# A change to a kernel

A Trainium2 kernel in raw Bass. Each change is traced through the code before it is run; then its result is given, and at the end why.

## The inputs

From the reference program:

~~~python
kernel_name = 'mk_prb_d1_jaxref_r8_938b06'
~~~

The reference program's inputs, by name, type and shape:

~~~text
L0_attn_x: float32 [16, 256, 128]
L0_attn_ln1_w: float32 [128]
L0_attn_ln1_b: float32 [128]
L0_attn_Wqk: float32 [32, 128]
L0_attn_bqk: float32 [32]
L0_attn_Wv: float32 [256, 128]
L0_attn_bv: float32 [256]
L0_attn_Wg: float32 [256, 128]
L0_attn_bg: float32 [256]
L0_attn_Wo: float32 [128, 256]
L0_attn_bo: float32 [128]
L0_attn_ln2_w: float32 [128]
L0_attn_ln2_b: float32 [128]
L0_attn_gamma: float32 [4, 32]
L0_attn_beta: float32 [4, 32]
L0_attn_pos_emb: float32 [65]
L0_ffn_W_r: float32 [128, 128]
L0_ffn_W_k: float32 [128, 128]
L0_ffn_W_v: float32 [128, 128]
L0_ffn_mu_r: float32 [128]
L0_ffn_mu_k: float32 [128]
~~~

## The kernel

This version passes the check below. Parts that the changes do not touch are left out, as marked.

~~~python
from contextlib import ExitStack
import concourse.bass as bass
from concourse import mybir
# ... lines 4 to 9 stand in the diff
D = 128
QK = 32
E = 256
EC = E // P
GROUP = 64
UNIT = 512
NB = UNIT // SEQ
NT = UNIT // P
MAX_REL = 32
EPS = 1e-5
W_QK, W_V, W_G, W_O, W_R, W_K, W_F = 0, 64, 320, 576, 832, 960, 1088
W_ALL = 1216
V_LN1W, V_LN1B, V_MUR, V_MUK, V_BG, V_BQK, V_HEADS = 0, 1, 2, 3, 4, 6, 7
V_ALL = 11
C_ID, C_ROPE, C_HEADEYE, C_MASK, C_SEL, C_SPLIT = 0, 128, 384, 416, 544, 672
C_ALL = 675
def block_kernel(nc, x, weights, vectors, bv, bo, ln2_w, ln2_b, pos_emb, consts, out):
    tokens = x.shape[0] * x.shape[1]
    units = tokens // UNIT
    assert x.shape[1] == SEQ and tokens % UNIT == 0 and units % 2 == 0 and units >= 4
    x_units = x.rearrange("(u b) (t p) d -> u p (b t) d", b=NB, p=P)
    out_units = out.rearrange("(u b) (t p) d -> u p (b t) d", b=NB, p=P)
    scratch = nc.dram_tensor("bias_rows", (GROUP, P), F32, kind="Internal").ap()
    with ExitStack() as ctx:
        def sb(name, shape, dt=F32):
            return ctx.enter_context(nc.sbuf_tensor(name, shape, dt))
        def sem(name):
            return ctx.enter_context(nc.semaphore(name))
        w = sb("w", [P, W_ALL])
        vec = sb("vec", [P, V_ALL])
        cst = sb("cst", [P, C_ALL])
        brow = sb("brow", [P, E + D])
        bhi = sb("bhi", [P, E + D], BF16)
        bmid = sb("bmid", [P, E + D], BF16)
        brest = sb("brest", [P, E + D])
        brest2 = sb("brest2", [P, E + D])
        bsum = sb("bsum", [P, E + D])
        bsum2 = sb("bsum2", [P, E + D])
        bv3 = sb("bv3", [P, 2, E], BF16)
        bo3 = sb("bo3", [P, NT, D], BF16)
        ones = sb("ones", [P, P], BF16)
        ln2w = sb("ln2w", [P, D])
        ln2b = sb("ln2b", [P, D])
        pos = sb("pos", [2 * MAX_REL + 1, 1])
        posb = sb("posb", [2 * MAX_REL + 1, GROUP])
# ... lines 55 to 77 stand in the diff
        kr = sb("kr", [P, UNIT])
        kact = sb("kact", [P, UNIT])
        rt = sb("rt", [P, UNIT])
        ffn = sb("ffn", [P, UNIT])
        xb = sb("xb", [P, NT, D])
# ... lines 83 to 96 stand in the diff
        mv2 = sb("mv2", [P, NT, 2])
        var3 = sb("var3", [P, NT])
        rstd3 = sb("rstd3", [P, NT])
        o1 = sb("o1", [P, NT, D])
        Y = sb("Y", [P, NT, D])
# ... lines 102 to 113 stand in the diff
        biasrow_stored, bias_loaded = sem("biasrow_stored"), sem("bias_loaded")
# ... lines 115 to 151 stand in the diff
        def _(sp):
# ... lines 153 to 169 stand in the diff
                sp.dma_start(out_units[u], Y[:]).then_inc(y_stored, 16)
            slot(0, 0, True)
            with sp.Fori(0, units // 2 - 2) as j:
                slot(j, 1, True)
                slot(j + 1, 0, True)
            slot(units // 2 - 2, 1, True)
            slot(units // 2 - 1, 0, False)
            slot(units // 2 - 1, 1, False)
            sp.wait_ge(y_stored, 16 * units)
# ... lines 179 to 402 stand in the diff
            act.dma_start(vec[:], vectors).then_inc(vec_loaded, 16)
            act.dma_start(pos[:], pos_emb.unsqueeze(1)).then_inc(pos_loaded, 16)
            act.dma_start(brow[:, 0:E], bv.unsqueeze(0).to_broadcast([P, E])).then_inc(brow_loaded, 16)
            act.dma_start(brow[:, E:E + D], bo.unsqueeze(0).to_broadcast([P, D])).then_inc(brow_loaded, 16)
            act.dma_start(ln2w[:], ln2_w.unsqueeze(0).to_broadcast([P, D])).then_inc(ln2_loaded, 16)
# ... lines 408 to 419 stand in the diff
                               ACT.Identity).then_inc(xnT_ready, 1)
            def silu_qk(n):
# ... lines 422 to 458 stand in the diff
                act.activation(kr[:], p_k, ACT.Relu).then_inc(kr_ready, 1)
                act.wait_ge(r_done, u + 1)
# ... lines 461 to 546 stand in the diff
                if later(u):
                    pe.wait_ge(o1_ready, NT * u)
                for t in range(NT):
                    last = pe.matmul(p_r[:, tile(t)], xr[:].rearrange("p b n -> p (b n)")[:, tile(t)],
                                     w[:, W_R:W_R + D], start=True, stop=True)
# ... lines 552 to 564 stand in the diff
                        pe.matmul(p_att[:, c, tile(t)], v[:, t, c * P:(c + 1) * P], a2[:, t, :],
                                  start=(t == 0), stop=False, skip_group_check=True)
                pe.wait_ge(kact_ready, u + 1)
                for t in range(NT):
                    last = pe.matmul(p_ffn[:, tile(t)], kact[:, tile(t)], wf[:],
                                     start=True, stop=True)
# ... lines 571 to 594 stand in the diff
                          start=True, stop=False, skip_group_check=True)
                pe.wait_ge(gated_ready, EC * (u + 1))
                for t in range(NT):
                    for c in range(EC):
                        last = pe.matmul(p_o[:, tile(t)], gated[:, c, tile(t)],
                                         w[:, W_O + c * D:W_O + (c + 1) * D], start=False,
                                         stop=(c == EC - 1), skip_group_check=True)
                last.then_inc(o_done, 1)
                if more:
                    rotary_heads(u + 1)
                    project_values(u + 1)
            pipeline(pe, first, slot)
def constants():
    import numpy as np
    half = QK // 2
    c = np.zeros((P, C_ALL), np.float32)
    c[:, C_ID:C_ID + P] = np.eye(P)
    inv = np.float32(10000.0) ** (-np.arange(half, dtype=np.float32) / np.float32(half))
    angle = np.arange(SEQ, dtype=np.float32)[None, :] * inv.astype(np.float32)[:, None]
    cos, sin = np.cos(angle.astype(np.float64)), np.sin(angle.astype(np.float64))
    table = np.concatenate([cos, cos, -sin, sin])
    c[:, C_ROPE:C_ROPE + SEQ] = np.concatenate([table, table])
    c[:, C_HEADEYE:C_HEADEYE + QK] = np.tile(np.eye(QK), (4, 1))
    block = np.arange(P) // GROUP
    c[:, C_MASK:C_MASK + P] = np.where(block[:, None] == block[None, :], 0.0, -3e38)
    away = np.minimum(np.abs(np.arange(P) - (GROUP - 1)), MAX_REL)
    c[:, C_SEL:C_SEL + P] = np.arange(P)[:, None] == away[None, :]
    c[0:3, C_SPLIT:C_SPLIT + 3] = np.eye(3)
    return c
def kernel(L0_attn_x, L0_attn_ln1_w, L0_attn_ln1_b, L0_attn_Wqk, L0_attn_bqk, L0_attn_Wv, L0_attn_bv,
           L0_attn_Wg, L0_attn_bg, L0_attn_Wo, L0_attn_bo, L0_attn_ln2_w, L0_attn_ln2_b, L0_attn_gamma,
           L0_attn_beta, L0_attn_pos_emb, L0_ffn_W_r, L0_ffn_W_k, L0_ffn_W_v, L0_ffn_mu_r, L0_ffn_mu_k):
    import numpy as np
    import concourse.bacc as bacc
    from concourse.bass_utils import run_bass_kernel_spmd
    x = np.ascontiguousarray(L0_attn_x)
    half = QK // 2
    swap = np.r_[half:QK, 0:half]
    wo = np.asarray(L0_attn_Wo).T
# ... lines 634 to 637 left out
    vectors[:, V_LN1W] = L0_attn_ln1_w
    vectors[:, V_LN1B] = L0_attn_ln1_b
    vectors[:, V_MUR] = L0_ffn_mu_r
    vectors[:, V_MUK] = L0_ffn_mu_k
    vectors[:, V_BG:V_BG + EC] = np.asarray(L0_attn_bg).reshape(EC, P).T
    bqk, gamma, beta = np.asarray(L0_attn_bqk), np.asarray(L0_attn_gamma), np.asarray(L0_attn_beta)
    vectors[0:2 * QK, V_BQK] = np.concatenate([bqk, bqk[swap]])
# ... lines 645 to 658 left out
~~~

## The check

Each version is built for the chip and then run in the instruction-level simulator with its race detector on. The run must end, and the outputs must be finite and agree with the reference within bounds. A version can fail by a data race, a semaphore race, a deadlock, NaN or inf, wrong values, a read of memory that it has not written, or a refusal by the build. The simulator fills memory that was never written with NaN and refuses most reads of bytes that still belong to an earlier tile.

## Change 1, to the kernel above

~~~diff
--- before.py
+++ after.py
@@ -4,6 +4,7 @@
 ALU = mybir.AluOpType
 ACT = mybir.ActivationFunctionType
 F32 = mybir.dt.float32
+F32R = mybir.dt.float32r
 BF16 = mybir.dt.bfloat16
 P = 128
 SEQ = 256
@@ -55,23 +56,24 @@
         biasrow = sb("biasrow", [GROUP, P])
         bias = sb("bias", [P, P])
         heads = sb("heads", [P, 4 * QK])
-        mhalf = sb("mhalf", [P, NT])
-        eps = sb("eps", [P, NT])
+        mhalf = sb("mhalf", [P, 2, NT])
         wf = sb("wf", [P, D])
+        wn = sb("wn", [P, W_O])
+        whi = sb("whi", [P, W_O], F32R)
+        wlo = sb("wlo", [P, W_O], F32R)
+        ln1b_wide = sb("ln1b_wide", [P, P])
+        pbias = sb("pbias", [P, EC + 1])
         X = [sb(f"X{p}", [P, NT, D]) for p in range(2)]
         st = sb("st", [P, NT, 6])
         mv = sb("mv", [P, NT, 2])
-        var1 = sb("var1", [P, NT])
-        rstd1 = sb("rstd1", [P, NT])
-        var2a = sb("var2a", [P, NT])
-        var2b = sb("var2b", [P, NT])
-        var2 = sb("var2", [P, NT])
-        rstd12a = sb("rstd12a", [P, NT])
-        rstd12 = sb("rstd12", [P, NT])
+        var = sb("var", [P, 2, NT])
+        rstd = sb("rstd", [P, 2, NT])
+        shift1 = sb("shift1", [P, NT])
         xn = sb("xn", [P, NT, D])
         xa = sb("xa", [P, NT, D])
         xnT = sb("xnT", [P, NB, SEQ + 1])
-        xaT = sb("xaT", [P, UNIT])
+        xhi = sb("xhi", [P, UNIT], F32R)
+        xlo = sb("xlo", [P, UNIT], F32R)
         step = sb("step", [P, NB, SEQ])
         xr = sb("xr", [P, NB, SEQ])
         xk = sb("xk", [P, NB, SEQ])
@@ -83,14 +85,13 @@
         rest = sb("rest", [P, UNIT])
         s = sb("s", [2 * QK, UNIT])
         Z = sb("Z", [P, NB, SEQ])
-        q = sb("q", [2 * QK, UNIT])
+        hd = sb("hd", [P, UNIT])
         k = sb("k", [QK, UNIT])
         lk = sb("lk", [P, NT, QK])
         v = sb("v", [P, NT, E])
         g = [sb(f"g{p}", [P, EC, UNIT]) for p in range(2)]
         a1 = sb("a1", [P, NT, P])
         a2 = sb("a2", [P, NT, P])
-        kvT = sb("kvT", [P, NB * EC, QK])
         kv = sb("kv", [2 * QK, NB, E])
         gated = sb("gated", [P, EC, UNIT])
         st2 = sb("st2", [P, NT, 6])
@@ -102,12 +103,13 @@
         ps = ctx.enter_context(nc.psum_tensor("ps", [P, 8, 512], F32))
         ident = cst[:, C_ID:C_ID + P]
         rope = cst[:, C_ROPE:C_ROPE + SEQ]
-        p_lk = p_kvT = p_qk = ps[:, 0, :]
-        p_heads = p_k = p_kv = ps[:, 1, :]
+        p_lk = p_kv = p_qk = ps[:, 0, :]
+        p_heads = p_k = ps[:, 1, :]
         p_r = p_o = ps[:, 2, :]
         p_att = p_v = ps[:, 3:5, :]
         p_scores = p_ffn = ps[:, 5, :]
         p_xn, p_xa = ps[:, 6, :], ps[:, 7, :]
+        p_posrow = ps[0:GROUP, 3, 0:P]
         p_g = ps[:, 6:8, :]
         w_loaded, vec_loaded, cst_loaded = sem("w_loaded"), sem("vec_loaded"), sem("cst_loaded")
         brow_loaded, ln2_loaded, pos_loaded = sem("brow_loaded"), sem("ln2_loaded"), sem("pos_loaded")
@@ -115,37 +117,39 @@
         x_loaded = [sem(f"x_loaded{p}") for p in range(2)]
         y_stored = sem("y_stored")
         setup_dve, setup_pe, setup_pool = sem("setup_dve"), sem("setup_pe"), sem("setup_pool")
-        split_step = sem("split_step")
-        stats_ready, aggr_ready = sem("stats_ready"), sem("aggr_ready")
-        pool_small = sem("pool_small")
-        rstd1_ready, rstd3_ready = sem("rstd1_ready"), sem("rstd3_ready")
-        xn_ready, xT_done = sem("xn_ready"), sem("xT_done")
-        xaT_ready, xnT_ready = sem("xaT_ready"), sem("xnT_ready")
+        split_step, posrow_ready = sem("split_step"), sem("posrow_ready")
+        w_split, pbias_done, pbias_ready = sem("w_split"), sem("pbias_done"), sem("pbias_ready")
+        stats_ready, aggr_ready, var_ready = sem("stats_ready"), sem("aggr_ready"), sem("var_ready")
+        rstd_ready, shift1_ready = sem("rstd_ready"), sem("shift1_ready")
+        xa_ready, xn_ready, xT_done = sem("xa_ready"), sem("xn_ready"), sem("xT_done")
+        xhi_ready, xlo_ready, xnT_ready = sem("xhi_ready"), sem("xlo_ready"), sem("xnT_ready")
         step_ready, mix_ready = sem("step_ready"), sem("mix_ready")
         qk_done, s_ready, Z_ready = sem("qk_done"), sem("s_ready"), sem("Z_ready")
         heads_done, lk_done = sem("heads_done"), sem("lk_done")
-        q_ready, lk_ready = sem("q_ready"), sem("lk_ready")
+        heads_ready, lk_ready = sem("heads_ready"), sem("lk_ready")
         g_done, g_ready, v_done, v_ready = sem("g_done"), sem("g_ready"), sem("v_done"), sem("v_ready")
         scores_done, a1_ready, a2_ready = sem("scores_done"), sem("a1_ready"), sem("a2_ready")
         k_done, kr_ready, kact_ready = sem("k_done"), sem("kr_ready"), sem("kact_ready")
         r_done, rt_ready = sem("r_done"), sem("rt_ready")
         ffnv_done, ffn_ready, xb_ready, rest_ready = (
             sem("ffnv_done"), sem("ffn_ready"), sem("xb_ready"), sem("rest_ready"))
-        kvT_done, kvT_ready, kv_done, kv_ready = (
-            sem("kvT_done"), sem("kvT_ready"), sem("kv_done"), sem("kv_ready"))
+        kv_done, kv_ready = sem("kv_done"), sem("kv_ready")
         att_done, gated_ready, o_done = sem("att_done"), sem("gated_ready"), sem("o_done")
-        stats3_ready, aggr3_ready, o1_ready, y_ready = (
-            sem("stats3_ready"), sem("aggr3_ready"), sem("o1_ready"), sem("y_ready"))
+        stats3_ready, aggr3_ready, var3_ready, rstd3_ready, o1_ready, y_ready = (
+            sem("stats3_ready"), sem("aggr3_ready"), sem("var3_ready"), sem("rstd3_ready"),
+            sem("o1_ready"), sem("y_ready"))
         block = ctx.enter_context(nc.Block())
         def later(u):
             return not isinstance(u, int) or u > 0
-        def pipeline(eng, first, slot):
+        def pipeline(eng, first, slot, last=None):
             first()
             slot(0, 0, True)
             with eng.Fori(0, units // 2 - 1) as j:
                 slot(j, 1, True)
                 slot(j + 1, 0, True)
             slot(units // 2 - 1, 1, False)
+            if last:
+                last()
         def following(i, p):
             return (i, 1) if p == 0 else (i + 1, 0)
         @block.sync
@@ -153,17 +157,19 @@
             sp.dma_start(X[0][:], x_units[0]).then_inc(x_loaded[0], 16)
             sp.dma_start(w[:], weights).then_inc(w_loaded, 16)
             sp.dma_start(X[1][:], x_units[1]).then_inc(x_loaded[1], 16)
-            sp.wait_ge(setup_dve, 2)
+            sp.wait_ge(posrow_ready, 1)
             sp.dma_start(scratch, biasrow[:]).then_inc(biasrow_stored, 16)
             sp.wait_ge(biasrow_stored, 16)
             skewed = bass.AP(scratch.tensor, GROUP - 1, [[P - 1, GROUP], [1, GROUP]])
-            sp.wait_ge(setup_dve, 3)
+            sp.wait_ge(posrow_ready, 2)
             for h in range(P // GROUP):
                 at = slice(h * GROUP, (h + 1) * GROUP)
                 sp.dma_start(bias[at, at], skewed).then_inc(bias_loaded, 16)
             def slot(i, p, load):
                 u = i * 2 + p
                 if load:
+                    sp.wait_ge(xa_ready, u + 1)
+                    sp.wait_ge(xn_ready, u + 1)
                     sp.wait_ge(xb_ready, u + 1)
                     sp.dma_start(X[p][:], x_units[u + 2]).then_inc(x_loaded[p], 16)
                 sp.wait_ge(y_ready, NT * (u + 1))
@@ -179,224 +185,258 @@
         @block.gpsimd
         def _(pool):
             pool.memset(mhalf[:], -0.5).then_inc(setup_pool, 1)
-            pool.memset(eps[:], EPS).then_inc(setup_pool, 1)
             pool.memset(ones[:], 1.0).then_inc(setup_pool, 1)
             for b in range(NB):
                 pool.memset(xnT[:, b, 0:1], 0.0).then_inc(setup_pool, 1)
-            pool.wait_ge(setup_pool, 3 + NB)
+            pool.wait_ge(setup_pool, 2 + NB)
             pool.wait_ge(cst_loaded, 16)
-            def rstds(i, p, n):
-                base = n * 5
-                pool.wait_ge(aggr_ready, NT * (n + 1))
-                pool.tensor_tensor(var1[:], mv[:, :, 1], eps[:], ALU.add).then_inc(pool_small, 1)
-                pool.wait_ge(pool_small, base + 1)
-                if later(n):
+            def rstds(n):
+                pool.wait_ge(var_ready, 2 * (n + 1))
+                if later(n):
+                    pool.wait_ge(xa_ready, n)
                     pool.wait_ge(xn_ready, n)
-                pool.tensor_tensor(rstd1[:], var1[:], mhalf[:], ALU.pow).then_inc(pool_small, 1)
-                pool.wait_ge(pool_small, base + 2)
-                pool.tensor_tensor(var2a[:], rstd1[:], rstd1[:], ALU.mult).then_inc(pool_small, 1)
-                pool.wait_ge(pool_small, base + 3)
-                pool.tensor_tensor(var2b[:], var2a[:], mv[:, :, 1], ALU.mult).then_inc(pool_small, 1)
-                pool.wait_ge(pool_small, base + 4)
-                pool.tensor_tensor(var2[:], var2b[:], eps[:], ALU.add).then_inc(pool_small, 1)
-                pool.wait_ge(pool_small, base + 5)
-                pool.tensor_tensor(rstd12a[:], var2[:], mhalf[:], ALU.pow).then_inc(rstd1_ready, 1)
-                pool.wait_ge(rstd1_ready, 2 * n + 1)
-                pool.tensor_tensor(rstd12[:], rstd12a[:], rstd1[:], ALU.mult).then_inc(rstd1_ready, 1)
-            def rotate(n):
-                pool.wait_ge(s_ready, n + 1)
-                if later(n):
-                    pool.wait_ge(lk_done, n)
+                pool.tensor_tensor(rstd[:], var[:], mhalf[:], ALU.pow).then_inc(rstd_ready, 1)
+            def first():
+                rstds(0)
+            def slot(i, p, more):
+                u = i * 2 + p
+                pool.wait_ge(xnT_ready, u + 1)
+                if later(u):
+                    pool.wait_ge(mix_ready, 2 * u)
+                pool.tensor_tensor(step[:], xnT[:, :, 1:SEQ + 1], xnT[:, :, 0:SEQ],
+                                   ALU.subtract).then_inc(step_ready, 1)
+                if more:
+                    rstds(u + 1)
+                pool.wait_ge(s_ready, u + 1)
+                if later(u):
+                    pool.wait_ge(heads_done, u)
                 pool.tensor_tensor(Z[0:2 * QK, :, :], s[:].rearrange("p (b n) -> p b n", b=NB),
                                    rope[0:2 * QK, :].unsqueeze(1).to_broadcast([2 * QK, NB, SEQ]),
                                    ALU.mult).then_inc(Z_ready, 1)
-            def shift(n):
-                pool.wait_ge(xnT_ready, n + 1)
-                if later(n):
-                    pool.wait_ge(mix_ready, 2 * n)
-                pool.tensor_tensor(step[:], xnT[:, :, 1:SEQ + 1], xnT[:, :, 0:SEQ],
-                                   ALU.subtract).then_inc(step_ready, 1)
-            def first():
-                rstds(0, 0, 0)
-                rotate(0)
-                shift(0)
-            def slot(i, p, more):
-                u = i * 2 + p
-                if more:
-                    rstds(i, p, u + 1)
-                pool.wait_ge(kr_ready, u + 1)
-                if later(u):
-                    pool.wait_ge(ffnv_done, u)
-                pool.tensor_tensor(kact[:], kr[:], kr[:], ALU.mult).then_inc(kact_ready, 1)
                 pool.wait_ge(ln2_loaded, 32)
                 pool.wait_ge(x_loaded[p], 16 * (i + 1))
                 if later(u):
                     pool.wait_ge(rest_ready, u)
                 pool.tensor_tensor(xb[:], X[p][:], ln2b[:].unsqueeze(1).to_broadcast([P, NT, D]),
                                    ALU.add).then_inc(xb_ready, 1)
+                if later(u):
+                    rstd3s(u - 1)
+                pool.wait_ge(kr_ready, u + 1)
+                if later(u):
+                    pool.wait_ge(ffnv_done, u)
+                pool.tensor_tensor(kact[:], kr[:], kr[:], ALU.mult).then_inc(kact_ready, 1)
                 pool.wait_ge(ffn_ready, u + 1)
                 pool.wait_ge(xb_ready, u + 1)
                 if later(u):
                     pool.wait_ge(y_ready, NT * u)
                 pool.tensor_tensor(rest[:], ffn[:], xb[:].rearrange("p t d -> p (t d)"),
                                    ALU.add).then_inc(rest_ready, 1)
-                if more:
-                    rotate(u + 1)
-                    shift(u + 1)
-                pool.wait_ge(aggr3_ready, NT * (u + 1))
-                pool.tensor_tensor(var3[:], mv2[:, :, 1], eps[:], ALU.add).then_inc(rstd3_ready, 1)
-                pool.wait_ge(rstd3_ready, 2 * u + 1)
-                if later(u):
-                    pool.wait_ge(y_ready, NT * u)
-                pool.tensor_tensor(rstd3[:], var3[:], mhalf[:], ALU.pow).then_inc(rstd3_ready, 1)
-            pipeline(pool, first, slot)
+            def rstd3s(n):
+                pool.wait_ge(var3_ready, n + 1)
+                if later(n):
+                    pool.wait_ge(y_ready, NT * n)
+                pool.tensor_tensor(rstd3[:], var3[:], mhalf[:, 0, :], ALU.pow).then_inc(rstd3_ready, 1)
+            def last():
+                rstd3s(units - 1)
+            pipeline(pool, first, slot, last)
         @block.vector
         def _(dve):
             def put(ins, n):
                 ins.then_inc(split_step, 1)
                 dve.wait_ge(split_step, n)
-            def biases():
+            def split_weights():
+                dve.wait_ge(w_loaded, 16)
+                dve.tensor_scalar(wn[:], w[:, 0:W_O], vec[:, V_LN1W:V_LN1W + 1], None, ALU.mult
+                                  ).then_inc(w_split, 1)
+                dve.wait_ge(w_split, 1)
+                dve.tensor_copy(whi[:], wn[:]).then_inc(w_split, 1)
+                dve.wait_ge(w_split, 2)
+                dve.tensor_tensor(wlo[:], wn[:], whi[:].bitcast(F32), ALU.subtract
+                                  ).then_inc(w_split, 1)
+            def column_biases():
+                dve.wait_ge(pbias_done, 1)
+                dve.tensor_tensor(pbias[:], vec[:, V_BG:V_BG + EC + 1], p_scores[:, E:E + EC + 1],
+                                  ALU.add).then_inc(pbias_ready, 1)
+            def row_biases():
                 dve.wait_ge(brow_loaded, 32)
-                put(dve.tensor_copy(bhi[:], brow[:]), 1)
-                put(dve.tensor_tensor(brest[:], brow[:], bhi[:], ALU.subtract), 2)
-                put(dve.tensor_copy(bmid[:], brest[:]), 3)
-                put(dve.tensor_tensor(brest2[:], brest[:], bmid[:], ALU.subtract), 4)
+                put(dve.tensor_tensor(brow[:, 0:E], brow[:, 0:E], p_scores[:, 0:E], ALU.add), 1)
+                put(dve.tensor_copy(bhi[:], brow[:]), 2)
+                put(dve.tensor_tensor(brest[:], brow[:], bhi[:], ALU.subtract), 3)
+                put(dve.tensor_copy(bmid[:], brest[:]), 4)
+                put(dve.tensor_tensor(brest2[:], brest[:], bmid[:], ALU.subtract), 5)
                 split = cst[:, C_SPLIT:C_SPLIT + 3]
-                put(dve.tensor_scalar(bsum[:], bhi[:], split[:, 0:1], None, ALU.mult), 5)
+                put(dve.tensor_scalar(bsum[:], bhi[:], split[:, 0:1], None, ALU.mult), 6)
                 put(dve.scalar_tensor_tensor(out=bsum2[:], in0=bmid[:], scalar=split[:, 1:2],
-                                             in1=bsum[:], op0=ALU.mult, op1=ALU.add), 6)
+                                             in1=bsum[:], op0=ALU.mult, op1=ALU.add), 7)
                 put(dve.scalar_tensor_tensor(out=bsum[:], in0=brest2[:], scalar=split[:, 2:3],
-                                             in1=bsum2[:], op0=ALU.mult, op1=ALU.add), 7)
+                                             in1=bsum2[:], op0=ALU.mult, op1=ALU.add), 8)
                 dve.tensor_copy(bv3[:], bsum[:, 0:E].unsqueeze(1).to_broadcast([P, 2, E])
                                 ).then_inc(setup_dve, 1)
-                dve.wait_ge(w_loaded, 16)
-                dve.tensor_scalar(wf[:], w[:, W_F:W_F + D], 0.5, None, ALU.mult).then_inc(setup_dve, 1)
                 dve.tensor_copy(bo3[:], bsum[:, E:E + D].unsqueeze(1).to_broadcast([P, NT, D])
                                 ).then_inc(setup_dve, 1)
+                dve.tensor_scalar(wf[:], w[:, W_F:W_F + D], 0.5, None, ALU.mult).then_inc(setup_dve, 1)
             def head_matrix():
-                dve.wait_ge(cst_loaded, 16)
-                dve.wait_ge(vec_loaded, 16)
                 for h in range(4):
                     dve.tensor_scalar(heads[:, h * QK:(h + 1) * QK], cst[:, C_HEADEYE:C_HEADEYE + QK],
                                       vec[:, V_HEADS + h:V_HEADS + h + 1], None, ALU.mult
                                       ).then_inc(setup_dve, 1)
                 for b in range(NB):
                     dve.tensor_copy(Z[2 * QK:P, b, :], rope[2 * QK:P, :]).then_inc(setup_dve, 1)
-            def position_bias():
+            def wide_columns():
+                dve.wait_ge(cst_loaded, 16)
+                dve.wait_ge(vec_loaded, 16)
+                dve.tensor_scalar(ln1b_wide[:], cst[:, C_ID:C_ID + P], 0.0,
+                                  vec[:, V_LN1B:V_LN1B + 1], ALU.mult, ALU.add).then_inc(setup_dve, 1)
                 dve.wait_ge(pos_loaded, 16)
                 dve.tensor_scalar(posb[:], cst[0:2 * MAX_REL + 1, C_ID:C_ID + GROUP], 0.0,
                                   pos[:, 0:1], ALU.mult, ALU.add).then_inc(setup_dve, 1)
+            def position_bias():
                 dve.wait_ge(setup_pe, 1)
-                dve.tensor_copy(biasrow[:], p_scores[0:GROUP, 0:P]).then_inc(setup_dve, 1)
-                dve.tensor_copy(bias[:], cst[:, C_MASK:C_MASK + P]).then_inc(setup_dve, 1)
+                dve.tensor_copy(biasrow[:], p_posrow).then_inc(posrow_ready, 1)
+                dve.tensor_copy(bias[:], cst[:, C_MASK:C_MASK + P]).then_inc(posrow_ready, 1)
             def stats(i, p, n):
                 dve.wait_ge(x_loaded[p], 16 * (i + 1))
                 for t in range(NT):
                     dve.bn_stats(st[:, t, :], X[p][:, t, :]).then_inc(stats_ready, 1)
-            def aggregate():
+            def variances(n):
                 for t in range(NT):
                     dve.bn_aggr(mv[:, t, :], st[:, t, :]).then_inc(aggr_ready, 1)
-            def norm(p, n):
-                dve.wait_ge(rstd1_ready, 2 * (n + 1))
+                dve.wait_ge(aggr_ready, NT * (n + 1))
+                dve.tensor_scalar(var[:, 0, :], mv[:, :, 1], EPS, None, ALU.add
+                                  ).then_inc(var_ready, 1)
+                dve.tensor_scalar(var[:, 1, :], mv[:, :, 1], 1.0 + EPS, EPS * EPS, ALU.mult, ALU.add
+                                  ).then_inc(var_ready, 1)
+            def shift(n):
+                dve.wait_ge(rstd_ready, n + 1)
+                if later(n):
+                    dve.wait_ge(xn_ready, n)
+                dve.scalar_tensor_tensor(out=shift1[:], in0=mv[:, :, 0], scalar=-1.0,
+                                         in1=rstd[:, 0, :], op0=ALU.mult, op1=ALU.mult
+                                         ).then_inc(shift1_ready, 1)
+            def norm_twice(p, n):
+                dve.wait_ge(rstd_ready, n + 1)
                 if later(n):
                     dve.wait_ge(xT_done, n)
                 for t in range(NT):
-                    dve.tensor_scalar(xa[:, t, :], X[p][:, t, :], mv[:, t, 0:1], rstd12[:, t:t + 1],
-                                      ALU.subtract, ALU.mult)
-                for t in range(NT):
-                    last = dve.tensor_scalar(xn[:, t, :], X[p][:, t, :], mv[:, t, 0:1],
-                                             rstd1[:, t:t + 1], ALU.subtract, ALU.mult)
-                last.then_inc(xn_ready, 1)
-            def mix(n):
-                dve.wait_ge(step_ready, n + 1)
-                if later(n):
-                    dve.wait_ge(r_done, n)
-                for dst, mu in ((xk, V_MUK), (xr, V_MUR)):
-                    dve.scalar_tensor_tensor(out=dst[:], in0=step[:], scalar=vec[:, mu:mu + 1],
-                                             in1=xnT[:, :, 0:SEQ], op0=ALU.mult, op1=ALU.add
-                                             ).then_inc(mix_ready, 1)
+                    last = dve.tensor_scalar(xa[:, t, :], X[p][:, t, :], mv[:, t, 0:1],
+                                             rstd[:, 1, t:t + 1], ALU.subtract, ALU.mult)
+                last.then_inc(xa_ready, 1)
+            def low_part(n):
+                dve.wait_ge(xhi_ready, n + 1)
+                if later(n):
+                    dve.wait_ge(v_done, 2 * n)
+                dve.tensor_tensor(xlo[:], p_xa, xhi[:].bitcast(F32), ALU.subtract
+                                  ).then_inc(xlo_ready, 1)
+            def mix(dst, mu):
+                dve.scalar_tensor_tensor(out=dst[:], in0=step[:], scalar=vec[:, mu:mu + 1],
+                                         in1=xnT[:, :, 0:SEQ], op0=ALU.mult, op1=ALU.add
+                                         ).then_inc(mix_ready, 1)
             def linear_keys(n):
                 dve.wait_ge(lk_done, n + 1)
                 if later(n):
-                    dve.wait_ge(kvT_done, n)
+                    dve.wait_ge(kv_done, n)
                 dve.tensor_copy(lk[:].rearrange("p t d -> p (t d)"), p_lk[:, 0:NT * QK]
                                 ).then_inc(lk_ready, 1)
+            def gate(p, n):
+                for c in range(EC):
+                    dve.wait_ge(g_ready, EC * n + c + 1)
+                    if later(n):
+                        dve.wait_ge(o_done, n)
+                    dve.wait_ge(att_done, EC * n + c + 1)
+                    dve.tensor_tensor(gated[:, c, :], p_att[:, c, :], g[p][:, c, :], ALU.mult
+                                      ).then_inc(gated_ready, 1)
+            def out_norm(n):
+                dve.wait_ge(o_done, n + 1)
+                for t in range(NT):
+                    dve.bn_stats(st2[:, t, :], p_o[:, t * D:(t + 1) * D]).then_inc(stats3_ready, 1)
+            def out_variances(n):
+                for t in range(NT):
+                    dve.bn_aggr(mv2[:, t, :], st2[:, t, :]).then_inc(aggr3_ready, 1)
+                dve.wait_ge(aggr3_ready, NT * (n + 1))
+                dve.tensor_scalar(var3[:], mv2[:, :, 1], EPS, None, ALU.add).then_inc(var3_ready, 1)
+                for t in range(NT):
+                    dve.scalar_tensor_tensor(out=o1[:, t, :], in0=p_o[:, t * D:(t + 1) * D],
+                                             scalar=mv2[:, t, 0:1], in1=ln2w[:],
+                                             op0=ALU.subtract, op1=ALU.mult).then_inc(o1_ready, 1)
+            def output(n):
+                dve.wait_ge(o1_ready, NT * (n + 1))
+                dve.wait_ge(rest_ready, n + 1)
+                if later(n):
+                    dve.wait_ge(y_stored, 16 * n)
+                dve.wait_ge(rstd3_ready, n + 1)
+                for t in range(NT):
+                    dve.scalar_tensor_tensor(out=Y[:, t, :], in0=o1[:, t, :],
+                                             scalar=rstd3[:, t:t + 1], in1=rest[:, t * D:(t + 1) * D],
+                                             op0=ALU.mult, op1=ALU.add).then_inc(y_ready, 1)
             def first():
                 stats(0, 0, 0)
                 dve.wait_ge(stats_ready, NT)
-                aggregate()
+                variances(0)
+                wide_columns()
+                norm_twice(0, 0)
+                shift(0)
+                split_weights()
+                column_biases()
+                low_part(0)
+                head_matrix()
                 position_bias()
-                head_matrix()
-                biases()
-                norm(0, 0)
-                mix(0)
-                linear_keys(0)
+                row_biases()
             def slot(i, p, more):
                 u = i * 2 + p
                 if more:
                     ni, np_ = following(i, p)
                     stats(ni, np_, u + 1)
+                if later(u):
+                    gate(1 - p, u - 1)
                 if more:
                     dve.wait_ge(stats_ready, NT * (u + 2))
+                if later(u):
+                    dve.wait_ge(r_done, u)
+                dve.wait_ge(step_ready, u + 1)
+                mix(xk, V_MUK)
+                if more:
+                    variances(u + 1)
+                if later(u):
+                    dve.wait_ge(ln2_loaded, 32)
+                    out_norm(u - 1)
+                    dve.wait_ge(stats3_ready, NT * u)
+                mix(xr, V_MUR)
+                if later(u):
+                    out_variances(u - 1)
+                if more:
+                    shift(u + 1)
                 dve.wait_ge(bias_loaded, 32)
                 dve.wait_ge(scores_done, u + 1)
                 dve.scalar_tensor_tensor(out=a1[:], in0=p_scores.rearrange("p (t j) -> p t j", t=NT),
                                          scalar=1.0 / GROUP,
                                          in1=bias[:].unsqueeze(1).to_broadcast([P, NT, P]),
                                          op0=ALU.mult, op1=ALU.add).then_inc(a1_ready, 1)
-                if more:
-                    aggregate()
+                linear_keys(u)
+                if later(u):
+                    dve.wait_ge(att_done, EC * u)
                 dve.wait_ge(a1_ready, u + 1)
-                if later(u):
-                    dve.wait_ge(att_done, 2 * u)
                 dve.scalar_tensor_tensor(out=a2[:], in0=a1[:], scalar=0.0, in1=a1[:],
                                          op0=ALU.max, op1=ALU.mult).then_inc(a2_ready, 1)
-                if more:
-                    norm(np_, u + 1)
-                dve.wait_ge(kvT_done, u + 1)
-                if later(u):
-                    dve.wait_ge(kv_done, u)
-                dve.tensor_copy(kvT[:].rearrange("p c d -> p (c d)"), p_kvT[:, 0:NB * EC * QK]
-                                ).then_inc(kvT_ready, 1)
+                if later(u):
+                    output(u - 1)
+                if more:
+                    norm_twice(np_, u + 1)
+                dve.wait_ge(rt_ready, u + 1)
+                if later(u):
+                    dve.wait_ge(rest_ready, u)
                 dve.wait_ge(ffnv_done, u + 1)
-                dve.wait_ge(rt_ready, u + 1)
-                if later(u):
-                    dve.wait_ge(rest_ready, u)
                 dve.scalar_tensor_tensor(out=ffn[:], in0=rt[:], scalar=1.0, in1=p_ffn,
                                          op0=ALU.add, op1=ALU.mult).then_inc(ffn_ready, 1)
-                for c in range(EC):
-                    dve.wait_ge(att_done, 2 * u + c + 1)
-                    dve.wait_ge(g_ready, EC * u + c + 1)
-                    if later(u):
-                        dve.wait_ge(o_done, u)
-                    dve.tensor_tensor(gated[:, c, :], p_att[:, c, :], g[p][:, c, :], ALU.mult
-                                      ).then_inc(gated_ready, 1)
-                if more:
-                    mix(u + 1)
-                dve.wait_ge(o_done, u + 1)
-                for t in range(NT):
-                    dve.bn_stats(st2[:, t, :], p_o[:, t * D:(t + 1) * D]).then_inc(stats3_ready, 1)
-                dve.wait_ge(stats3_ready, NT * (u + 1))
-                if more:
-                    linear_keys(u + 1)
-                for t in range(NT):
-                    dve.bn_aggr(mv2[:, t, :], st2[:, t, :]).then_inc(aggr3_ready, 1)
-                dve.wait_ge(ln2_loaded, 32)
-                dve.wait_ge(aggr3_ready, NT * (u + 1))
-                for t in range(NT):
-                    dve.scalar_tensor_tensor(out=o1[:, t, :], in0=p_o[:, t * D:(t + 1) * D],
-                                             scalar=mv2[:, t, 0:1], in1=ln2w[:],
-                                             op0=ALU.subtract, op1=ALU.mult).then_inc(o1_ready, 1)
-                dve.wait_ge(rstd3_ready, 2 * (u + 1))
-                dve.wait_ge(rest_ready, u + 1)
-                if later(u):
-                    dve.wait_ge(y_stored, 16 * u)
-                for t in range(NT):
-                    dve.wait_ge(o1_ready, NT * u + t + 1)
-                    dve.scalar_tensor_tensor(out=Y[:, t, :], in0=o1[:, t, :],
-                                             scalar=rstd3[:, t:t + 1], in1=rest[:, t * D:(t + 1) * D],
-                                             op0=ALU.mult, op1=ALU.add).then_inc(y_ready, 1)
-            pipeline(dve, first, slot)
+                if more:
+                    low_part(u + 1)
+            def last():
+                n = units - 1
+                gate(n % 2, n)
+                out_norm(n)
+                dve.wait_ge(stats3_ready, NT * units)
+                out_variances(n)
+                output(n)
+            pipeline(dve, first, slot, last)
         @block.scalar
         def _(act):
             act.dma_start(cst[:], consts).then_inc(cst_loaded, 16)
@@ -408,12 +448,19 @@
             act.dma_start(ln2b[:], ln2_b.unsqueeze(0).to_broadcast([P, D])).then_inc(ln2_loaded, 16)
             def column(c, rows=P):
                 return vec[0:rows, c:c + 1]
+            def norm(p, n):
+                act.wait_ge(shift1_ready, n + 1)
+                if later(n):
+                    act.wait_ge(xT_done, n)
+                for t in range(NT):
+                    last = act.activation(xn[:, t, :], X[p][:, t, :], ACT.Identity,
+                                          bias=shift1[:, t:t + 1], scale=rstd[:, 0, t:t + 1])
+                last.then_inc(xn_ready, 1)
             def transposed(n):
+                if later(n):
+                    act.wait_ge(v_done, 2 * n)
                 act.wait_ge(xT_done, n + 1)
-                if later(n):
-                    act.wait_ge(v_done, n)
-                act.activation(xaT[:], p_xa, ACT.Identity, bias=column(V_LN1B), scale=column(V_LN1W)
-                               ).then_inc(xaT_ready, 1)
+                act.activation(xhi[:], p_xa, ACT.Identity).then_inc(xhi_ready, 1)
                 if later(n):
                     act.wait_ge(mix_ready, 2 * n)
                 act.activation(xnT[:, :, 1:SEQ + 1], p_xn.rearrange("p (b n) -> p b n", b=NB),
@@ -422,37 +469,42 @@
                 act.wait_ge(qk_done, n + 1)
                 if later(n):
                     act.wait_ge(Z_ready, n)
-                act.activation(s[:], p_qk[0:2 * QK, :], ACT.Silu, bias=column(V_BQK, 2 * QK)
+                act.activation(s[:], p_qk[0:2 * QK, :], ACT.Silu, bias=pbias[0:2 * QK, EC:EC + 1]
                                ).then_inc(s_ready, 1)
             def silu_gate(p, n):
                 for c in range(EC):
                     act.wait_ge(g_done, EC * n + c + 1)
                     if c == 0 and later(n) and later(n - 1):
                         act.wait_ge(gated_ready, EC * (n - 1))
-                    act.activation(g[p][:, c, :], p_g[:, c, :], ACT.Silu, bias=column(V_BG + c)
+                    act.activation(g[p][:, c, :], p_g[:, c, :], ACT.Silu, bias=pbias[:, c:c + 1]
                                    ).then_inc(g_ready, 1)
-            def queries_keys(n):
+            def move_heads(n):
                 act.wait_ge(heads_done, n + 1)
                 if later(n):
-                    act.wait_ge(att_done, 2 * n)
-                act.activation(k[:], p_heads[2 * QK:3 * QK, :], ACT.Identity).then_inc(q_ready, 1)
-                act.activation(q[:], p_heads[0:2 * QK, :], ACT.Identity).then_inc(q_ready, 1)
+                    act.wait_ge(att_done, EC * n)
+                act.activation(hd[:], p_heads, ACT.Identity).then_inc(heads_ready, 1)
+                act.activation(k[:], p_heads[2 * QK:3 * QK, :], ACT.Identity).then_inc(heads_ready, 1)
             def silu_values(n):
                 for h in range(2):
-                    act.wait_ge(v_done, n + 1)
+                    act.wait_ge(v_done, 2 * n + h + 1)
                     if later(n):
                         act.wait_ge(att_done, 2 * n)
                     act.activation(v[:, 2 * h:2 * h + 2, :].rearrange("p t e -> p (t e)"),
                                    p_v[:, h, :], ACT.Silu).then_inc(v_ready, 1)
             def first():
-                act.wait_ge(vec_loaded, 16)
+                norm(0, 0)
                 transposed(0)
+                act.wait_ge(pbias_ready, 1)
                 silu_qk(0)
                 silu_gate(0, 0)
-                queries_keys(0)
+                move_heads(0)
                 silu_values(0)
             def slot(i, p, more):
                 u = i * 2 + p
+                if more:
+                    ni, np_ = following(i, p)
+                    act.wait_ge(x_loaded[np_], 16 * (ni + 1))
+                    norm(np_, u + 1)
                 act.wait_ge(k_done, u + 1)
                 if later(u):
                     act.wait_ge(kact_ready, u)
@@ -461,86 +513,107 @@
                 if later(u):
                     act.wait_ge(ffn_ready, u)
                 act.activation(rt[:], p_r, ACT.Tanh, scale=0.5).then_inc(rt_ready, 1)
+                act.wait_ge(kv_done, u + 1)
+                if later(u):
+                    act.wait_ge(att_done, EC * u)
+                for b in range(NB):
+                    act.activation(kv[QK:2 * QK, b, :], p_kv[b * QK:(b + 1) * QK, 0:E],
+                                   ACT.Identity, scale=1.0 / SEQ).then_inc(kv_ready, 1)
                 if more:
                     transposed(u + 1)
-                act.wait_ge(kv_done, u + 1)
-                if later(u):
-                    act.wait_ge(att_done, 2 * u)
-                act.activation(kv[QK:2 * QK, :, :].rearrange("p b e -> p (b e)"), p_kv[0:QK, :],
-                               ACT.Identity, scale=1.0 / SEQ).then_inc(kv_ready, 1)
-                if more:
                     silu_qk(u + 1)
                     silu_gate(1 - p, u + 1)
-                    queries_keys(u + 1)
+                    move_heads(u + 1)
                     silu_values(u + 1)
             pipeline(act, first, slot)
         @block.tensor
         def _(pe):
             pe.wait_ge(cst_loaded, 16)
-            pe.wait_ge(setup_dve, 1)
-            pe.matmul(p_scores[0:GROUP, 0:P], posb[:], cst[0:2 * MAX_REL + 1, C_SEL:C_SEL + P],
+            pe.wait_ge(setup_dve, 2)
+            pe.matmul(p_posrow, posb[:], cst[0:2 * MAX_REL + 1, C_SEL:C_SEL + P],
                       start=True, stop=True).then_inc(setup_pe, 1)
+            def ln1_biases():
+                pe.wait_ge(w_loaded, 16)
+                b = vec[:, V_LN1B:V_LN1B + 1]
+                pe.matmul(p_scores[:, 0:E], ln1b_wide[:], w[:, W_V:W_V + E], start=True, stop=True)
+                for c in range(EC):
+                    pe.matmul(p_scores[:, E + c:E + c + 1], w[:, W_G + c * P:W_G + (c + 1) * P], b,
+                              start=True, stop=True)
+                pe.matmul(p_scores[:, E + EC:E + EC + 1], w[:, W_QK:W_QK + P], b,
+                          start=True, stop=True).then_inc(pbias_done, 1)
             def tile(t):
                 return slice(t * P, (t + 1) * P)
             def transposes(n):
+                if later(n):
+                    pe.wait_ge(g_ready, EC * n)
+                pe.wait_ge(xa_ready, n + 1)
+                for t in range(NT):
+                    pe.transpose(p_xa[:, tile(t)], xa[:, t, :], ident)
                 pe.wait_ge(xn_ready, n + 1)
-                if later(n):
-                    pe.wait_ge(g_ready, EC * n)
-                for t in range(NT):
-                    pe.transpose(p_xa[:, tile(t)], xa[:, t, :], ident)
                 for t in range(NT):
                     last = pe.transpose(p_xn[:, tile(t)], xn[:, t, :], ident)
                 last.then_inc(xT_done, 1)
+            def project(dst, at):
+                pe.matmul(dst, whi[:, at:at + P], xhi[:], start=True, stop=False)
+                pe.matmul(dst, wlo[:, at:at + P], xhi[:], start=False, stop=False)
+                return pe.matmul(dst, whi[:, at:at + P], xlo[:], start=False, stop=True)
             def project_qk(n):
-                pe.wait_ge(xaT_ready, n + 1)
-                if later(n):
-                    pe.wait_ge(kvT_ready, n)
-                pe.matmul(p_qk[0:2 * QK, :], w[:, W_QK:W_QK + 2 * QK], xaT[:], start=True, stop=True
-                          ).then_inc(qk_done, 1)
+                pe.wait_ge(xlo_ready, n + 1)
+                if later(n):
+                    pe.wait_ge(kv_ready, NB * n)
+                project(p_qk, W_QK).then_inc(qk_done, 1)
             def project_gate(n):
                 pe.wait_ge(xnT_ready, n + 1)
                 for c in range(EC):
-                    pe.matmul(p_g[:, c, :], w[:, W_G + c * P:W_G + (c + 1) * P], xaT[:],
-                              start=True, stop=True).then_inc(g_done, 1)
+                    project(p_g[:, c, :], W_G + c * P).then_inc(g_done, 1)
             def rotary_heads(n):
+                if later(n):
+                    pe.wait_ge(kr_ready, n)
                 pe.wait_ge(Z_ready, n + 1)
-                z = Z[:].rearrange("p b n -> p (b n)")
-                if later(n):
-                    pe.wait_ge(kv_ready, n)
-                pe.matmul(p_heads, heads[:], z, start=True, stop=True).then_inc(heads_done, 1)
-                for t in range(NT):
-                    last = pe.matmul(p_lk[:, t * QK:(t + 1) * QK], z[:, tile(t)],
-                                     heads[:, 3 * QK:4 * QK], start=True, stop=True)
-                last.then_inc(lk_done, 1)
+                pe.matmul(p_heads, heads[:], Z[:].rearrange("p b n -> p (b n)"), start=True, stop=True
+                          ).then_inc(heads_done, 1)
             def project_values(n):
                 if later(n):
                     pe.wait_ge(gated_ready, EC * n)
+                wv = slice(W_V, W_V + E)
                 for h in range(2):
                     pe.matmul(p_v[:, h, :], ones[:], bv3[:].rearrange("p a e -> p (a e)"),
                               start=True, stop=False, skip_group_check=True)
                     for t in range(2):
-                        last = pe.matmul(p_v[:, h, t * E:(t + 1) * E], xaT[:, tile(2 * h + t)],
-                                         w[:, W_V:W_V + E], start=False, stop=True,
+                        x = tile(2 * h + t)
+                        dst = p_v[:, h, t * E:(t + 1) * E]
+                        pe.matmul(dst, xhi[:, x], whi[:, wv], start=False, stop=False,
+                                  skip_group_check=True)
+                        pe.matmul(dst, xhi[:, x], wlo[:, wv], start=False, stop=False,
+                                  skip_group_check=True)
+                        last = pe.matmul(dst, xlo[:, x], whi[:, wv], start=False, stop=True,
                                          skip_group_check=True)
-                last.then_inc(v_done, 1)
+                    last.then_inc(v_done, 1)
+            def linear_keys(n):
+                for t in range(NT):
+                    last = pe.transpose(p_lk[:, t * QK:(t + 1) * QK], hd[3 * QK:P, tile(t)],
+                                        cst[3 * QK:P, C_ID + 3 * QK:C_ID + P])
+                last.then_inc(lk_done, 1)
             def first():
                 transposes(0)
-                pe.wait_ge(w_loaded, 16)
+                ln1_biases()
+                pe.wait_ge(w_split, 3)
                 project_qk(0)
                 project_gate(0)
-                pe.wait_ge(setup_dve, 10 + NB)
-                pe.wait_ge(setup_pool, 3 + NB)
+                pe.wait_ge(setup_dve, 9 + NB)
+                pe.wait_ge(setup_pool, 2 + NB)
                 rotary_heads(0)
                 project_values(0)
             def slot(i, p, more):
                 u = i * 2 + p
-                pe.wait_ge(q_ready, 2 * (u + 1))
                 if later(u):
                     pe.wait_ge(ffn_ready, u)
-                for t in range(NT):
-                    last = pe.matmul(p_scores[:, tile(t)], k[0:QK, tile(t)], q[0:QK, tile(t)],
+                pe.wait_ge(heads_ready, 2 * (u + 1))
+                for t in range(NT):
+                    last = pe.matmul(p_scores[:, tile(t)], k[0:QK, tile(t)], hd[0:QK, tile(t)],
                                      start=True, stop=True)
                 last.then_inc(scores_done, 1)
+                linear_keys(u)
                 pe.wait_ge(mix_ready, 2 * (u + 1))
                 pe.matmul(p_k, w[:, W_K:W_K + D], xk[:].rearrange("p b n -> p (b n)"),
                           start=True, stop=True).then_inc(k_done, 1)
@@ -552,13 +625,11 @@
                 last.then_inc(r_done, 1)
                 pe.wait_ge(v_ready, 2 * (u + 1))
                 pe.wait_ge(lk_ready, u + 1)
-                for b in range(NB):
-                    for c in range(EC):
-                        at = (b * EC + c) * QK
-                        for t in range(2):
-                            last = pe.matmul(p_kvT[:, at:at + QK], v[:, 2 * b + t, c * P:(c + 1) * P],
-                                             lk[:, 2 * b + t, :], start=(t == 0), stop=(t == 1))
-                last.then_inc(kvT_done, 1)
+                for t in range(2):
+                    for b in range(NB):
+                        last = pe.matmul(p_kv[b * QK:(b + 1) * QK, 0:E], lk[:, 2 * b + t, :],
+                                         v[:, 2 * b + t, :], start=(t == 0), stop=(t == 1))
+                last.then_inc(kv_done, 1)
                 pe.wait_ge(a2_ready, u + 1)
                 for c in range(EC):
                     for t in range(NT):
@@ -571,24 +642,16 @@
                 last.then_inc(ffnv_done, 1)
                 if more:
                     transposes(u + 1)
-                pe.wait_ge(kvT_ready, u + 1)
-                pe.wait_ge(kr_ready, u + 1)
-                for b in range(NB):
-                    for c in range(EC):
-                        last = pe.transpose(p_kv[0:QK, b * E + c * P:b * E + (c + 1) * P],
-                                            kvT[:, b * EC + c, :], ident)
-                last.then_inc(kv_done, 1)
-                if more:
-                    project_qk(u + 1)
-                pe.wait_ge(kv_ready, u + 1)
+                pe.wait_ge(kv_ready, NB * (u + 1))
                 for c in range(EC):
                     for b in range(NB):
                         last = pe.matmul(p_att[:, c, b * SEQ:(b + 1) * SEQ],
                                          kv[QK:2 * QK, b, c * P:(c + 1) * P],
-                                         q[QK:2 * QK, b * SEQ:(b + 1) * SEQ],
+                                         hd[QK:2 * QK, b * SEQ:(b + 1) * SEQ],
                                          start=False, stop=True, skip_group_check=True)
                     last.then_inc(att_done, 1)
                 if more:
+                    project_qk(u + 1)
                     project_gate(u + 1)
                 pe.wait_ge(rt_ready, u + 1)
                 pe.matmul(p_o, ones[:], bo3[:].rearrange("p t d -> p (t d)"),
~~~

### Trace

Step 1. The hunks in order.
- Header: `F32R` is added.
- Buffers: `eps`, `var1`, `rstd1`, `xaT`, `q` and `kvT` go. `wn`, `whi`, `wlo`, `ln1b_wide`, `pbias`, `var`, `rstd` [P,2,NT], `shift1`, `xhi`, `xlo` and `hd` come.
- PSUM: bank 0 holds qk/lk/kv, bank 1 heads/k. `p_posrow` is in bank 3; bank 5 now also holds bias products.
- Semaphores: regrouped, with new `posrow_ready`, `w_split`, `pbias_*`, `var*`, `shift1_ready`, `xa_ready`, `xhi/xlo_ready`. `pipeline` gains `last`.
- SP: waits on `posrow_ready`, `xa_ready`, `xn_ready`.
- Pool: one pow for both rstds; `rstd3s` runs a slot late.
- DVE: ln1 weight folding, hi/lo splits, gate and output delayed one slot.
- ACT: makes `xn`, `xhi`, `hd`, and per-`b` kv copies.
- PE: three-product projections, transposed linear keys, direct kv.

Step 2. Arithmetic of the double norm. The old result is (var+e)^-1/2 · (var/(var+e)+e)^-1/2, which equals (var + e·var + e²)^-1/2. The new line has `1.0 + EPS, EPS * EPS, ALU.mult, ALU.add`: identical. `shift1` is -mean·rstd, and ACT computes scale·x+bias, so `xn` is unchanged.

Step 3. Folding ln1. `wn` multiplies rows by ln1w, whose partition is the input channel. ln1b@W enters through `p_scores`: columns 0:256 for V, 256 and 257 for the gate, 258 for qk. `vec[:, V_BG:V_BG + EC + 1]` is columns 4, 5, 6, namely bg0, bg1, bqk. That matches `pbias[:, c]` and `pbias[0:64, EC]`. `wn` spans 576 columns, exactly through W_G's end. The dropped lo·lo term is second order.

Step 4. Setup counts. `setup_dve`: ln1b_wide 1, posb 2, four heads 6, NB=2 Z rows 8, then bv3, bo3, wf give 11. PE waits `9 + NB` = 11. Pool: mhalf, ones, two memsets = 4 = `2 + NB`. Does PE read `vec` before it arrives? PE's `wait_ge(setup_dve, 2)` follows DVE's `wait_ge(vec_loaded, 16)`, so it does not.

Step 5. Could scores overwrite bank 5 while `row_biases` reads it? Scores of unit 0 come after PE's wait for 11, and bv3 depends on the read through the `put` chain. Bank 3 similarly: `position_bias` precedes `row_biases` on DVE, and `p_v` is written after 11. Both hazards end at that one wait.

Step 6. Startup cycle? DVE: norm_twice(0), shift(0), split, then `pbias_done`. PE reaches `ln1_biases` after xa_ready 1 and xn_ready 1; ACT's norm(0) needs shift1_ready 1 only. DVE low_part(0) needs xhi_ready 1, which ACT gives after xT_done 1. PE then needs w_split 3 and xlo_ready 1. ACT waits for pbias_ready 1 after transposed(0). All are served in order.

ACT's norm(0) has no x_loaded wait, but DVE waited for X[0] before the chain ending in shift1_ready.

Step 7. Slot 0. Pool: step needs xnT_ready 1; rstds(1) needs var_ready 4. DVE: stats(1), mix xk after step_ready 1, variances(1) brings var_ready to 4. Pool then gives rstd_ready 2 and does Z(0), so PE's rotary_heads(0) proceeds. DVE shift(1) needs rstd_ready 2 and xn_ready 1, both met. Scores follow heads_ready 2.

Step 8. Middle slot u. DVE gate(u-1) uses att_done through 2u, posted by PE in slot u-1 before that PE slot waits for gated_ready 2u. No cycle. DVE then does mix xk, variances(u+1), out_norm(u-1) on o_done u. PE, after p_o, waits Z_ready u+1; Pool gets there after var_ready, which DVE posts before waiting for o_done.

rstd3s(u-1) needs var3_ready u, posted before DVE's scores wait. output(u-1) needs rest_ready u, from Pool's slot u-1. PE p_r waits o1_ready 4u, posted before DVE needs scores.

ACT norm(u+1) needs shift1_ready u+2; DVE reaches it with no kr from slot u. The queue order therefore has a finish.

Step 9. Last trip. DVE `last` does gate(1, units-1), parity right as units is even, then output. Pool `last` supplies rstd3_ready = units. SP waits for y_ready 4·units. Counts agree. In the loop at j=0, u-1=0 gives waits on zero, harmless.

Step 10. Reuse of small buffers. `rstd` is rewritten after xa_ready n and xn_ready n, covering DVE and ACT readers; DVE's shift is covered because ACT waited for it. `var` is rewritten after norm_twice saw rstd_ready. `shift1` waits xn_ready n. `var3` follows output(n-1)'s rstd3_ready wait; `rstd3` waits y_ready.

X[p] reload waits xa, xn and xb, so three readers are done and stats precedes xa on DVE.

Step 11. `xhi`/`xlo`. Rewritten after v_done 2n; two increments per unit are posted, the second being PE's last read. DVE's read of `xhi` in low_part precedes xlo_ready, which PE awaited. A wait on 2n is exact.

Step 12. Banks 6 and 7. ACT reads 7, then 6; DVE reads 7 after xhi_ready. Gate products wait xlo_ready (through project_qk) and xnT_ready. Next transposes wait g_ready 2n. No two engines share a bank there.

Step 13. Bank 0. qk read by ACT ends before heads_ready; linear-key transposes follow heads_ready 2(u+1). DVE reads lk, posts lk_ready; kv follows it. ACT posts kv_ready twice; project_qk waits `NB * n`. Bank 1: heads read twice by ACT before p_k; rotary waits kr_ready n.

Step 14. kv groups: `for t` is outside `for b`, so two groups are open in bank 0. They write partitions 0:32 and 32:64. Does one start clear the other's bits? The Trainium skill's PSUM page makes the zero region bank × written quadrants, so different quadrants are independent. The second-trip matmuls accumulate rightly.

Step 15. Legality. The transpose takes `hd[3 * QK:P]` with identity rows and columns 96:128, a true 32×32 identity; the skill's TensorE page lists 96 among legal start partitions. att uses kv and hd both at 32:64. ACT's copies shift partitions by whole quadrants. `xhi`, `xlo`, `whi`, `wlo` are all written as F32R by their producers, and subtractions view hi as F32. Low parts read PSUM in one input only.

How groups open in separate quadrants are checked is not shown; the Trainium skill does not say.

Step 16. Same-engine read-after-write on DVE: split_weights, variances, o1 to Y, a1 to a2 and stats each carry a wait. `hd`, `k` and `kv` rewrites wait att_done 2n, and scores and key transposes precede that on PE. `Z` waits heads_done, its only reader now. `lk` waits kv_done n. `g` waits gated_ready EC(n-1).

Step 17. Weighing. No fault was found. The riskiest new access is DVE's read of `p_xa` beside ACT and the later gate writes; project_qk's `pe.wait_ge(xlo_ready, n + 1)` closes it. Residual doubt lies with how interleaved kv groups are checked and with builder rules on partition 96 operands. The forecast is a pass.

Verdict before the run: it passes the check (chance of passing: 82 in 100).

### Result

The version passed the check.

## Why change 1 passed

A near version failed with a data race:

~~~text
RaceCondition: Single-core race (core 0)
READ(biasrow) without proper synchronization with prior op WRITE(biasrow) which is DVE instruction #29, but this READ is only synchronized with DVE instructions through #23. The current op is SDMA packets on HWDGE queue of SP (qSPDynamicHW) engines 0,1,2,3,4,5,6,7,8,9,10,11,12,13,14,15 (#3 on engine 0).
Prior Instruction I-321 : DVE TensorCopy wait:S[setup_pe]>=1 out=[dt.float32@biasrow_set:[[128, 64], [1, 128]]] in=[dt.float32@ps_set+1536:[[4096, 64], [1, 128]]]  update:S[setup_dve]++1
[cut]
~~~

From that version to this one:

~~~diff
--- before.py
+++ after.py
@@ -118,5 +118,5 @@
         y_stored = sem("y_stored")
         setup_dve, setup_pe, setup_pool = sem("setup_dve"), sem("setup_pe"), sem("setup_pool")
-        split_step = sem("split_step")
+        split_step, posrow_ready = sem("split_step"), sem("posrow_ready")
         w_split, pbias_done, pbias_ready = sem("w_split"), sem("pbias_done"), sem("pbias_ready")
         stats_ready, aggr_ready, var_ready = sem("stats_ready"), sem("aggr_ready"), sem("var_ready")
@@ -158,9 +158,9 @@
             sp.dma_start(w[:], weights).then_inc(w_loaded, 16)
             sp.dma_start(X[1][:], x_units[1]).then_inc(x_loaded[1], 16)
-            sp.wait_ge(setup_dve, 3)
+            sp.wait_ge(posrow_ready, 1)
             sp.dma_start(scratch, biasrow[:]).then_inc(biasrow_stored, 16)
             sp.wait_ge(biasrow_stored, 16)
             skewed = bass.AP(scratch.tensor, GROUP - 1, [[P - 1, GROUP], [1, GROUP]])
-            sp.wait_ge(setup_dve, 4)
+            sp.wait_ge(posrow_ready, 2)
             for h in range(P // GROUP):
                 at = slice(h * GROUP, (h + 1) * GROUP)
@@ -293,6 +293,6 @@
             def position_bias():
                 dve.wait_ge(setup_pe, 1)
-                dve.tensor_copy(biasrow[:], p_posrow).then_inc(setup_dve, 1)
-                dve.tensor_copy(bias[:], cst[:, C_MASK:C_MASK + P]).then_inc(setup_dve, 1)
+                dve.tensor_copy(biasrow[:], p_posrow).then_inc(posrow_ready, 1)
+                dve.tensor_copy(bias[:], cst[:, C_MASK:C_MASK + P]).then_inc(posrow_ready, 1)
             def stats(i, p, n):
                 dve.wait_ge(x_loaded[p], 16 * (i + 1))
@@ -601,5 +601,5 @@
                 project_qk(0)
                 project_gate(0)
-                pe.wait_ge(setup_dve, 11 + NB)
+                pe.wait_ge(setup_dve, 9 + NB)
                 pe.wait_ge(setup_pool, 2 + NB)
                 rotary_heads(0)
~~~

The easiest break is SP's store of `biasrow`. DVE's `first()` now calls `wide_columns()`, then `head_matrix()`, then `position_bias()`. The passing version gives the two copies their own semaphore: `biasrow` raises `posrow_ready` to 1 and `bias` raises it to 2. SP's `sp.wait_ge(posrow_ready, 1)` and `sp.wait_ge(posrow_ready, 2)` can therefore be met by those writes alone.

The near version counted them on `setup_dve` and had SP wait for 3. Increments 1 and 2 are `ln1b_wide` and `posb`; 3 to 6 are the head columns, 7 and 8 the `Z` rows, and `biasrow` only the ninth. The wait passes at the first head column. The message agrees: the DMA is synchronized through DVE #23, the first head column by count, while the write is #29, six later. SP's wait for 4 before the skewed loads has the same fault, met at the second head column while `bias` is the tenth increment; the message does not name that pair.

The earlier passing kernel ran `position_bias()` before `head_matrix()`, so `biasrow` and `bias` were increments 2 and 3, as its waits said. With both removed from `setup_dve`, PE's total falls from `11 + NB` to `9 + NB`, which is 11.

The rule comes from the code's counts and the message: a threshold must include the producer's own increment, that of a later compute instruction or a drain on its engine, or one issued behind a wait that covers the producer.

The trace in hindsight. The forecast was right. Step 4 came nearest to what decided the case: it recounts `setup_dve` to 11 and so confirms PE's `9 + NB`. Yet step 1 only lists that SP "waits on `posrow_ready`", and no later step matches SP's thresholds 1 and 2 with the `biasrow` and `bias` copies, the place where the near version raced. Step 15 left open how groups in separate quadrants are checked, and step 17 added the partition 96 operands; the pass settles that the build and the simulator accept both, and nothing about the chip.

To carry over. When setup work that increments a shared counting semaphore is reordered, recount every wait on it, those that gate a DMA on its issuing engine included, and check that each threshold reaches the increment of the write it guards.
